# A change to a kernel

A Trainium2 kernel in Tile for eight cores. Each change is traced through the code before it is run; then its result is given, and at the end why.

## The inputs

From the reference program:

~~~python
kernel_name = 'mk_adj_resnorm_d2_adj_r2_8fed75'
_drawn_inputs = setup_float32
def setup_float32(seed: int=0):
    np.random.seed(seed)
    _w = jnp.asarray
    def _rec_inputs():
        import jax
        import jax.numpy as jnp
        _gk = jax.random.key(0)
        x = -0.0005207 + 1.001 * jax.random.normal(jax.random.fold_in(_gk, 1), (8192, 128), jnp.float32)
        _a = jax.random.bernoulli(jax.random.fold_in(_gk, 2), 0.000976562, (8192, 8192))
        _a = jnp.logical_or(_a, jnp.eye(8192, dtype=bool))
        _af = _a.astype(jnp.float32)
        _af = _af * jax.random.uniform(jax.random.fold_in(_gk, 3), (8192, 8192), jnp.float32, 0.05, 1)
        adj = _af
        return (x, adj)
    x, adj = _rec_inputs()
    def _L0_gnn_setup():
        import jax, jax.numpy as jnp
        import numpy as np
        IN_DIM = 128
        OUT_DIM = 128
        N = 8192
        key = jax.random.key(0)
        k_x, k_adj, k_w, k_b = jax.random.split(key, 4)
        x = jax.random.normal(k_x, (N, IN_DIM), dtype=jnp.float32)
        adj = jax.random.uniform(k_adj, (N, N), dtype=jnp.float32)
        bound = 1.0 / np.sqrt(2 * IN_DIM)
        W = jax.random.uniform(k_w, (OUT_DIM, 2 * IN_DIM), dtype=jnp.float32, minval=-bound, maxval=bound)
        b = jax.random.uniform(k_b, (OUT_DIM,), dtype=jnp.float32, minval=-bound, maxval=bound)
        return {'x': x, 'adj': adj, 'W': W, 'b': b}
    _L0_gnn_all = _L0_gnn_setup()
    _L0_gnn_in = {k: v for k, v in _L0_gnn_all.items() if k in ('W', 'b')}
    del _L0_gnn_all
    def _L1_gnn_setup():
        import jax, jax.numpy as jnp
        import numpy as np
        ALPHA = 0.1
        N, F = (8192, 128)
        key = jax.random.key(0)
        k1, k2, k3 = jax.random.split(key, 3)
        x = jax.random.normal(k1, (N, F), dtype=jnp.float32)
        adj = jax.random.uniform(k2, (N, N), dtype=jnp.float32)
        h = jax.random.normal(k3, (N, F), dtype=jnp.float32)
        return {'x': x, 'adj': adj, 'h': h}
    _L1_gnn_all = _L1_gnn_setup()
    _L1_gnn_in = {k: v for k, v in _L1_gnn_all.items() if k in ('h',)}
    del _L1_gnn_all
    return {'x': x, 'adj': adj, 'L0_gnn_W': _L0_gnn_in['W'], 'L0_gnn_b': _L0_gnn_in['b'], 'L1_gnn_h': _L1_gnn_in['h']}
def setup_float32(seed=0):
    import zlib
    import numpy as np
    out = dict(_drawn_inputs(seed))
    spreads = {}
    factors = {}
    for name, (base, spread) in spreads.items():
        noise = np.random.default_rng([zlib.crc32(name.encode()), seed]).standard_normal(out[name].shape)
        drawn = base * np.exp(spread * noise) if base else spread * noise
        out[name] = jnp.asarray(drawn.astype(out[name].dtype))
    for name, factor in factors.items():
        out[name] = (out[name] * factor).astype(out[name].dtype)
    return out
def setup_inputs():
    return {k: jnp.asarray(v).astype(jnp.bfloat16) for k, v in setup_float32(0).items()}
~~~

## The kernel

This version passes the check below.

~~~python
from concourse import bass, mybir
from concourse.masks import make_identity
from concourse.kernels.custom_comms.mesh import tile_mesh_allgather_device
FP = mybir.dt.float32
BF = mybir.dt.bfloat16
ALU = mybir.AluOpType
ACT = mybir.ActivationFunctionType
GROUPS = [list(range(8))]
EPS = 1e-5
def input_shard_spec():
    return {
        "adj": (("core_a", "core_b", "hbm"), None),
        "L1_gnn_h": (("core_a", "core_b", "hbm"), None),
    }
CHUNKS = [(0, 2), (2, 2), (4, 2), (6, 2)]
PLAN = {
    0: [],
    1: [],
    2: [(0, 0), (1, 0)],
    3: [(0, 1), (1, 1), (2, 0), (2, 1)],
}
def kernel(tc, ins, outs):
    nc = tc.nc
    x, adj, W, b, h = (ins[k] for k in ("x", "adj", "L0_gnn_W", "L0_gnn_b", "L1_gnn_h"))
    out = outs[0]
    pid = nc.sync.partition_id()
    NCH = len(CHUNKS)
    with (
        tc.sbuf_pool(name="const", bufs=1) as cpool,
        tc.sbuf_pool(name="wk", bufs=2) as wk,
        tc.psum_pool(name="pacc", bufs=1) as pacc,
    ):
        idb = cpool.tile([128, 128], BF, name="idb")
        make_identity(nc, idb[:])
        ones = cpool.tile([1, 128], BF, name="ones")
        nc.gpsimd.memset(ones[:], 1.0)
        epst = cpool.tile([128, 1], FP, name="epst")
        nc.gpsimd.memset(epst[:], EPS)
        wsb = cpool.tile([128, 256], BF, name="wsb")
        bsb = cpool.tile([1, 128], BF, name="bsb")
        xown = cpool.tile([128, 8, 128], BF, name="xown")
        hsb = cpool.tile([128, 8, 128], BF, name="hsb")
        h01 = cpool.tile([128, 8, 128], FP, name="h01")
        wT = cpool.tile([128, 2, 128], BF, name="wT")
        xT = cpool.tile([128, 8, 128], BF, name="xT")
        adjT = [cpool.tile([128, 32, n * 128], FP, name=f"adjT{c}") for c, (k0, n) in enumerate(CHUNKS)]
        x1all = [cpool.tile([128, 8, n, 128], BF, name=f"x1all{c}") for c, (k0, n) in enumerate(CHUNKS)]
        x1t = cpool.tile([128, 8, 128], FP, name="x1t")
        adjv = adj[:, :].rearrange("(b c k) (r g m) -> g r k c b m", c=32, k=8, g=4, m=256)
        xv = x[:, :].rearrange("(r p k) d -> p r (k d)", r=8, k=8)
        def layernorm(y, dst, n):
            st = wk.tile([128, n, 6], FP, name="st")
            mv = wk.tile([128, n, 2], FP, name="mv")
            rs = wk.tile([128, n, 1], FP, name="rs")
            for k in range(n):
                nc.vector.bn_stats(st[:, k, :], y[:, k, :])
            for k in range(n):
                nc.vector.bn_aggr(mv[:, k, :], st[:, k, :])
            nc.scalar.activation(rs[:], mv[:, :, 1:2], ACT.Sqrt, bias=epst[:])
            nc.vector.reciprocal(rs[:], rs[:])
            for k in range(n):
                nc.vector.tensor_scalar(dst[:, k, :], y[:, k, :], mv[:, k, 0:1], rs[:, k, 0:1],
                                        ALU.subtract, ALU.mult)
        acc = [pacc.tile([128, n * 128], FP, name=f"acc{c}") for c, (k0, n) in enumerate(CHUNKS)]
        def l1_unit(rc, kc):
            n = CHUNKS[rc][1]
            k0, nk = CHUNKS[kc]
            for r in range(8):
                for k in range(nk):
                    kk = k0 + k
                    av = adjT[rc][:, r * 4 + kk // 2, :].bitcast(BF).rearrange("p (i e) -> p e i", e=2)
                    nc.tensor.matmul(acc[rc][:], lhsT=x1all[kc][:, r, k, :], rhs=av[:, kk % 2, :],
                                     start=(kc == 0 and r == 0 and k == 0),
                                     stop=(kc == NCH - 1 and r == 7 and k == nk - 1))
        done = set()
        with tc.sbuf_pool(name="xp", bufs=1) as xpool, tc.sbuf_pool(name="nat", bufs=5) as npool:
            xall = xpool.tile([128, 8, 8, 128], BF, name="xall")
            for c, (k0, n) in enumerate(CHUNKS):
                hps = pacc.tile([128, n * 128], FP, name=f"hps{c}", tag="hps", bufs=2)
                for r in range(8):
                    if c == 0:
                        nc.sync.dma_start(out=xall[:, r].rearrange("p k d -> p (k d)"), in_=xv[:, r, :])
                    nt = npool.tile([128, n, 4, 256], BF, name="nat")
                    for g in range(4):
                        for k in range(n):
                            nc.sync.dma_start(out=nt[32 * g:32 * g + 32, k], in_=adjv[g, r, k0 + k])
                    nc.vector.transpose(
                        adjT[c][:, r * 4:r * 4 + 4, :].rearrange("p s (v t) -> p v s t", t=32),
                        nt[:].rearrange("p k b m -> p (k b) m").bitcast(FP).rearrange("p v (t s) -> p v s t", s=4))
                    if c == 0 and r == 0:
                        nc.scalar.dma_start(out=wsb[:], in_=W[:, :])
                        nc.scalar.dma_start(out=bsb[:], in_=b[:].unsqueeze(0))
                    if c == 0 and r == 5:
                        nc.sync.dma_start(
                            out=xown[:].rearrange("p k d -> p (k d)"),
                            in_=x[bass.ds(pid * 1024, 1024), :].rearrange("(p k) d -> p (k d)", k=8))
                        pw = pacc.tile([128, 4, 128], BF, name="pw", tag="misc", bufs=2)
                        for k in range(2):
                            nc.tensor.transpose(pw[:, k, :], wsb[:, k * 128:(k + 1) * 128], idb[:])
                        nc.scalar.copy(wT[:], pw[:, 0:2, :])
                        for gg in range(2):
                            px = pacc.tile([128, 4, 128], BF, name="px", tag="misc", bufs=2)
                            for k in range(4):
                                nc.tensor.transpose(px[:, k, :], xown[:, gg * 4 + k, :], idb[:])
                            nc.scalar.copy(xT[:, gg * 4:(gg + 1) * 4, :], px[:])
                    for k in range(8):
                        av = adjT[c][:, r * 4 + k // 2, :].bitcast(BF).rearrange("p (i e) -> p e i", e=2)
                        nc.tensor.matmul(hps[:], lhsT=xall[:, r, k, :], rhs=av[:, k % 2, :],
                                         start=(r == 0 and k == 0), stop=(r == 7 and k == 7))
                if c == 0:
                    nc.sync.dma_start(out=hsb[:].rearrange("p k d -> p (k d)"),
                                      in_=h[:, :].rearrange("(p k) d -> p (k d)", k=8))
                    nc.gpsimd.tensor_scalar(h01[:], hsb[:], 0.1, None, ALU.mult)
                hT = wk.tile([128, n * 128], BF, name="hT")
                nc.scalar.copy(hT[:], hps[:])
                wp = pacc.tile([128, n, 128], FP, name="wp", tag="misc", bufs=2)
                for k in range(n):
                    nc.tensor.matmul(wp[:, k, :], lhsT=xT[:, k0 + k, :], rhs=wT[:, 0, :], start=True, stop=False)
                    nc.tensor.matmul(wp[:, k, :], lhsT=ones[:], rhs=bsb[:], start=False, stop=False)
                    nc.tensor.matmul(wp[:, k, :], lhsT=hT[:, k * 128:(k + 1) * 128], rhs=wT[:, 1, :], start=False, stop=True)
                y = wk.tile([128, n, 128], FP, name="y")
                nc.vector.scalar_tensor_tensor(y[:], wp[:], 0.0, xown[:, k0:k0 + n, :], ALU.max, ALU.add)
                x1 = wk.tile([128, n, 128], BF, name="x1")
                layernorm(y, x1, n)
                nc.gpsimd.tensor_add(x1t[:, k0:k0 + n, :], h01[:, k0:k0 + n, :], x1[:])
                tile_mesh_allgather_device(tc, x1all[c][:].rearrange("p r k d -> p r (k d)"),
                                           x1[:].rearrange("p k d -> p (k d)"), "R p f -> S p R f",
                                           replica_groups=GROUPS)
                for u in PLAN[c]:
                    l1_unit(*u)
                    done.add(u)
        with tc.sbuf_pool(name="og", bufs=1) as opool:
            for kc in range(NCH - 1):
                for rc in range(NCH):
                    if (rc, kc) not in done:
                        l1_unit(rc, kc)
            ov = out[:, :].rearrange("(r p k) d -> p r (k d)", r=8, k=8)
            for c, (k0, n) in enumerate(CHUNKS):
                l1_unit(c, NCH - 1)
                oT = wk.tile([128, n * 128], BF, name="oT")
                nc.scalar.mul(oT[:], acc[c][:], 0.9)
                op = pacc.tile([128, n, 128], BF, name="op", tag="misc", bufs=2)
                for k in range(n):
                    nc.tensor.transpose(op[:, k, :], oT[:, k * 128:(k + 1) * 128], idb[:])
                y = wk.tile([128, n, 128], FP, name="y")
                nc.vector.tensor_add(y[:], op[:], x1t[:, k0:k0 + n, :])
                o = wk.tile([128, n, 128], BF, name="o")
                layernorm(y, o, n)
                og = opool.tile([128, 8, n, 128], BF, name=f"og{c}")
                tile_mesh_allgather_device(tc, og[:].rearrange("p r k d -> p r (k d)"),
                                           o[:].rearrange("p k d -> p (k d)"), "R p f -> S p R f",
                                           replica_groups=GROUPS)
                nc.sync.dma_start(out=ov[:, :, k0 * 128:(k0 + n) * 128], in_=og[:].rearrange("p r k d -> p r (k d)"))
~~~

## The check

Each version is built for the chip and then run in the instruction-level simulator with its race detector on. The run must end, and the outputs must be finite and agree with the reference within bounds. A version can fail by a data race, a semaphore race, a deadlock, NaN or inf, wrong values, a read of memory that it has not written, or a refusal by the build. The simulator fills memory that was never written with NaN and refuses most reads of bytes that still belong to an earlier tile. Tile gives a tile its slot at its first write; tiles of one tag take their slots in the order in which the code first writes them, while other ready work may be reordered; a deadlock over slots is found when the kernel is built.

## Change 1, to the kernel above

~~~diff
--- before.py
+++ after.py
@@ -1,3 +1,4 @@
+from collections import deque
 from concourse import bass, mybir
 from concourse.masks import make_identity
 from concourse.kernels.custom_comms.mesh import tile_mesh_allgather_device
@@ -5,30 +6,27 @@
 BF = mybir.dt.bfloat16
 ALU = mybir.AluOpType
 ACT = mybir.ActivationFunctionType
+ENG = mybir.EngineType
 GROUPS = [list(range(8))]
 EPS = 1e-5
+NCH = 4
+L1_PER_PIECE = 5
+X1_LAG = 5
 def input_shard_spec():
     return {
         "adj": (("core_a", "core_b", "hbm"), None),
         "L1_gnn_h": (("core_a", "core_b", "hbm"), None),
     }
-CHUNKS = [(0, 2), (2, 2), (4, 2), (6, 2)]
-PLAN = {
-    0: [],
-    1: [],
-    2: [(0, 0), (1, 0)],
-    3: [(0, 1), (1, 1), (2, 0), (2, 1)],
-}
 def kernel(tc, ins, outs):
     nc = tc.nc
     x, adj, W, b, h = (ins[k] for k in ("x", "adj", "L0_gnn_W", "L0_gnn_b", "L1_gnn_h"))
     out = outs[0]
     pid = nc.sync.partition_id()
-    NCH = len(CHUNKS)
     with (
         tc.sbuf_pool(name="const", bufs=1) as cpool,
         tc.sbuf_pool(name="wk", bufs=2) as wk,
         tc.psum_pool(name="pacc", bufs=1) as pacc,
+        tc.manual_schedule(engines={ENG.PE, ENG.DVE, ENG.Activation, ENG.SP}),
     ):
         idb = cpool.tile([128, 128], BF, name="idb")
         make_identity(nc, idb[:])
@@ -36,19 +34,26 @@
         nc.gpsimd.memset(ones[:], 1.0)
         epst = cpool.tile([128, 1], FP, name="epst")
         nc.gpsimd.memset(epst[:], EPS)
+        warm = cpool.tile([128, 1], FP, name="warm")
+        nc.scalar.activation(warm[:], epst[:], ACT.Sqrt, bias=epst[:])
         wsb = cpool.tile([128, 256], BF, name="wsb")
         bsb = cpool.tile([1, 128], BF, name="bsb")
         xown = cpool.tile([128, 8, 128], BF, name="xown")
         hsb = cpool.tile([128, 8, 128], BF, name="hsb")
-        h01 = cpool.tile([128, 8, 128], FP, name="h01")
         wT = cpool.tile([128, 2, 128], BF, name="wT")
         xT = cpool.tile([128, 8, 128], BF, name="xT")
-        adjT = [cpool.tile([128, 32, n * 128], FP, name=f"adjT{c}") for c, (k0, n) in enumerate(CHUNKS)]
-        x1all = [cpool.tile([128, 8, n, 128], BF, name=f"x1all{c}") for c, (k0, n) in enumerate(CHUNKS)]
+        adjT = [cpool.tile([128, 32, 256], FP, name=f"adjT{c}") for c in range(NCH)]
+        x1all = [cpool.tile([128, 8, 2, 128], BF, name=f"x1all{c}") for c in range(NCH)]
         x1t = cpool.tile([128, 8, 128], FP, name="x1t")
-        adjv = adj[:, :].rearrange("(b c k) (r g m) -> g r k c b m", c=32, k=8, g=4, m=256)
+        adjv = adj[:, :].rearrange("(c v q) (r g m) -> g q r c v m", c=32, v=8, g=4, m=256)
         xv = x[:, :].rearrange("(r p k) d -> p r (k d)", r=8, k=8)
-        def layernorm(y, dst, n):
+        def slots(t, q):
+            return t[:].rearrange("p (h k) d -> p k h d", h=2)[:, q]
+        def evac(ps, name, scale):
+            t = wk.tile([128, 2, 32, 4], BF, name=name)
+            nc.scalar.mul(t[:], ps[:].rearrange("p (v2 h c) -> p h c v2", h=2, c=32), scale)
+            return t[:].rearrange("p h c v -> p h (c v)")
+        def ln_stats(y, n=2):
             st = wk.tile([128, n, 6], FP, name="st")
             mv = wk.tile([128, n, 2], FP, name="mv")
             rs = wk.tile([128, n, 1], FP, name="rs")
@@ -57,43 +62,70 @@
             for k in range(n):
                 nc.vector.bn_aggr(mv[:, k, :], st[:, k, :])
             nc.scalar.activation(rs[:], mv[:, :, 1:2], ACT.Sqrt, bias=epst[:])
+            return mv, rs
+        def ln_norm(y, mv, rs, dst, n=2):
             nc.vector.reciprocal(rs[:], rs[:])
             for k in range(n):
                 nc.vector.tensor_scalar(dst[:, k, :], y[:, k, :], mv[:, k, 0:1], rs[:, k, 0:1],
                                         ALU.subtract, ALU.mult)
-        acc = [pacc.tile([128, n * 128], FP, name=f"acc{c}") for c, (k0, n) in enumerate(CHUNKS)]
+        acc = [pacc.tile([128, 256], FP, name=f"acc{c}") for c in range(NCH)]
+        def mov(c, r, k):
+            return adjT[c][:, r * 4 + k // 2, :].bitcast(BF).rearrange("p (i e) -> p e i", e=2)[:, k % 2, :]
+        l1q = deque()
         def l1_unit(rc, kc):
-            n = CHUNKS[rc][1]
-            k0, nk = CHUNKS[kc]
             for r in range(8):
-                for k in range(nk):
-                    kk = k0 + k
-                    av = adjT[rc][:, r * 4 + kk // 2, :].bitcast(BF).rearrange("p (i e) -> p e i", e=2)
-                    nc.tensor.matmul(acc[rc][:], lhsT=x1all[kc][:, r, k, :], rhs=av[:, kk % 2, :],
-                                     start=(kc == 0 and r == 0 and k == 0),
-                                     stop=(kc == NCH - 1 and r == 7 and k == nk - 1))
-        done = set()
-        with tc.sbuf_pool(name="xp", bufs=1) as xpool, tc.sbuf_pool(name="nat", bufs=5) as npool:
+                for hh in range(2):
+                    l1q.append((rc, kc, r, hh))
+        def l1_run(n):
+            while n and l1q:
+                rc, kc, r, hh = l1q.popleft()
+                nc.tensor.matmul(acc[rc][:], lhsT=x1all[kc][:, r, hh, :], rhs=mov(rc, r, kc + 4 * hh),
+                                 start=(kc == 0 and r == 0 and hh == 0),
+                                 stop=(kc == NCH - 1 and r == 7 and hh == 1))
+                n -= 1
+        st8 = {}
+        def epi_w(c):
+            hT = evac(st8["hps"], "hT", 1.0)
+            wp = pacc.tile([128, 2, 128], FP, name="wp", tag="misc", bufs=2)
+            for hh in range(2):
+                nc.tensor.matmul(wp[:, hh, :], lhsT=xT[:, c + 4 * hh, :], rhs=wT[:, 0, :], start=True, stop=False)
+                nc.tensor.matmul(wp[:, hh, :], lhsT=ones[:], rhs=bsb[:], start=False, stop=False)
+                nc.tensor.matmul(wp[:, hh, :], lhsT=hT[:, hh, :], rhs=wT[:, 1, :], start=False, stop=True)
+            st8["wp"] = wp
+        def epi_a(c):
+            y = wk.tile([128, 2, 128], FP, name="y")
+            nc.vector.scalar_tensor_tensor(y[:], st8["wp"][:], 0.0, slots(xown, c), ALU.max, ALU.add)
+            st8["ln"] = (y, *ln_stats(y))
+        def epi_b(c):
+            x1 = wk.tile([128, 2, 128], BF, name="x1")
+            ln_norm(*st8["ln"], x1)
+            tile_mesh_allgather_device(tc, x1all[c][:].rearrange("p r k d -> p r (k d)"),
+                                       x1[:].rearrange("p k d -> p (k d)"), "R p f -> S p R f",
+                                       replica_groups=GROUPS)
+            nc.gpsimd.tensor_add(slots(x1t, c), slots(x1t, c), x1[:])
+        with tc.sbuf_pool(name="xp", bufs=1) as xpool, tc.sbuf_pool(name="nat", bufs=6) as npool:
             xall = xpool.tile([128, 8, 8, 128], BF, name="xall")
-            for c, (k0, n) in enumerate(CHUNKS):
-                hps = pacc.tile([128, n * 128], FP, name=f"hps{c}", tag="hps", bufs=2)
+            for c in range(NCH):
+                hps = pacc.tile([128, 256], FP, name="hps", tag="hps", bufs=2)
                 for r in range(8):
                     if c == 0:
                         nc.sync.dma_start(out=xall[:, r].rearrange("p k d -> p (k d)"), in_=xv[:, r, :])
-                    nt = npool.tile([128, n, 4, 256], BF, name="nat")
+                    nt = npool.tile([128, 8, 256], BF, name="nat")
                     for g in range(4):
-                        for k in range(n):
-                            nc.sync.dma_start(out=nt[32 * g:32 * g + 32, k], in_=adjv[g, r, k0 + k])
+                        nc.sync.dma_start(out=nt[32 * g:32 * g + 32], in_=adjv[g, c, r])
                     nc.vector.transpose(
                         adjT[c][:, r * 4:r * 4 + 4, :].rearrange("p s (v t) -> p v s t", t=32),
-                        nt[:].rearrange("p k b m -> p (k b) m").bitcast(FP).rearrange("p v (t s) -> p v s t", s=4))
-                    if c == 0 and r == 0:
-                        nc.scalar.dma_start(out=wsb[:], in_=W[:, :])
-                        nc.scalar.dma_start(out=bsb[:], in_=b[:].unsqueeze(0))
-                    if c == 0 and r == 5:
+                        nt[:].bitcast(FP).rearrange("p v (t s) -> p v s t", s=4))
+                    for k in range(8):
+                        nc.tensor.matmul(hps[:], lhsT=xall[:, r, k, :], rhs=mov(c, r, k),
+                                         start=(r == 0 and k == 0), stop=(r == 7 and k == 7))
+                    if c == 0 and r == 3:
+                        nc.sync.dma_start(out=wsb[:], in_=W[:, :])
+                        nc.sync.dma_start(out=bsb[:], in_=b[:].unsqueeze(0))
                         nc.sync.dma_start(
                             out=xown[:].rearrange("p k d -> p (k d)"),
                             in_=x[bass.ds(pid * 1024, 1024), :].rearrange("(p k) d -> p (k d)", k=8))
+                    if c == 0 and r == 6:
                         pw = pacc.tile([128, 4, 128], BF, name="pw", tag="misc", bufs=2)
                         for k in range(2):
                             nc.tensor.transpose(pw[:, k, :], wsb[:, k * 128:(k + 1) * 128], idb[:])
@@ -103,51 +135,46 @@
                             for k in range(4):
                                 nc.tensor.transpose(px[:, k, :], xown[:, gg * 4 + k, :], idb[:])
                             nc.scalar.copy(xT[:, gg * 4:(gg + 1) * 4, :], px[:])
-                    for k in range(8):
-                        av = adjT[c][:, r * 4 + k // 2, :].bitcast(BF).rearrange("p (i e) -> p e i", e=2)
-                        nc.tensor.matmul(hps[:], lhsT=xall[:, r, k, :], rhs=av[:, k % 2, :],
-                                         start=(r == 0 and k == 0), stop=(r == 7 and k == 7))
-                if c == 0:
-                    nc.sync.dma_start(out=hsb[:].rearrange("p k d -> p (k d)"),
-                                      in_=h[:, :].rearrange("(p k) d -> p (k d)", k=8))
-                    nc.gpsimd.tensor_scalar(h01[:], hsb[:], 0.1, None, ALU.mult)
-                hT = wk.tile([128, n * 128], BF, name="hT")
-                nc.scalar.copy(hT[:], hps[:])
-                wp = pacc.tile([128, n, 128], FP, name="wp", tag="misc", bufs=2)
-                for k in range(n):
-                    nc.tensor.matmul(wp[:, k, :], lhsT=xT[:, k0 + k, :], rhs=wT[:, 0, :], start=True, stop=False)
-                    nc.tensor.matmul(wp[:, k, :], lhsT=ones[:], rhs=bsb[:], start=False, stop=False)
-                    nc.tensor.matmul(wp[:, k, :], lhsT=hT[:, k * 128:(k + 1) * 128], rhs=wT[:, 1, :], start=False, stop=True)
-                y = wk.tile([128, n, 128], FP, name="y")
-                nc.vector.scalar_tensor_tensor(y[:], wp[:], 0.0, xown[:, k0:k0 + n, :], ALU.max, ALU.add)
-                x1 = wk.tile([128, n, 128], BF, name="x1")
-                layernorm(y, x1, n)
-                nc.gpsimd.tensor_add(x1t[:, k0:k0 + n, :], h01[:, k0:k0 + n, :], x1[:])
-                tile_mesh_allgather_device(tc, x1all[c][:].rearrange("p r k d -> p r (k d)"),
-                                           x1[:].rearrange("p k d -> p (k d)"), "R p f -> S p R f",
-                                           replica_groups=GROUPS)
-                for u in PLAN[c]:
-                    l1_unit(*u)
-                    done.add(u)
+                    if c == 1 and r == 3:
+                        nc.sync.dma_start(out=hsb[:].rearrange("p k d -> p (k d)"),
+                                          in_=h[:, :].rearrange("(p k) d -> p (k d)", k=8))
+                        nc.gpsimd.tensor_scalar(x1t[:], hsb[:], 0.1, None, ALU.mult)
+                    if c > 0:
+                        if r == 0:
+                            epi_w(c - 1)
+                            epi_a(c - 1)
+                            for kc in range(c - 1):
+                                l1_unit(c - 1, kc)
+                        if r == 1:
+                            epi_b(c - 1)
+                        if r == X1_LAG:
+                            for rc in range(c):
+                                l1_unit(rc, c - 1)
+                        l1_run(L1_PER_PIECE)
+                    st8["hps"] = hps if r == 7 else st8.get("hps")
+            epi_w(NCH - 1)
+            epi_a(NCH - 1)
+            epi_b(NCH - 1)
+            for kc in range(NCH - 1):
+                l1_unit(NCH - 1, kc)
+            l1_run(10000)
         with tc.sbuf_pool(name="og", bufs=1) as opool:
-            for kc in range(NCH - 1):
-                for rc in range(NCH):
-                    if (rc, kc) not in done:
-                        l1_unit(rc, kc)
-            ov = out[:, :].rearrange("(r p k) d -> p r (k d)", r=8, k=8)
-            for c, (k0, n) in enumerate(CHUNKS):
+            ov = out[:, :].rearrange("(r p h k) d -> k p r h d", r=8, k=4, h=2)
+            for c in range(NCH):
                 l1_unit(c, NCH - 1)
-                oT = wk.tile([128, n * 128], BF, name="oT")
-                nc.scalar.mul(oT[:], acc[c][:], 0.9)
-                op = pacc.tile([128, n, 128], BF, name="op", tag="misc", bufs=2)
-                for k in range(n):
-                    nc.tensor.transpose(op[:, k, :], oT[:, k * 128:(k + 1) * 128], idb[:])
-                y = wk.tile([128, n, 128], FP, name="y")
-                nc.vector.tensor_add(y[:], op[:], x1t[:, k0:k0 + n, :])
-                o = wk.tile([128, n, 128], BF, name="o")
-                layernorm(y, o, n)
-                og = opool.tile([128, 8, n, 128], BF, name=f"og{c}")
+                l1_run(10000)
+                oT = evac(acc[c], "oT", 0.9)
+                op = pacc.tile([128, 2, 128], BF, name="op", tag="misc", bufs=2)
+                for hh in range(2):
+                    nc.tensor.transpose(op[:, hh, :], oT[:, hh, :], idb[:])
+                y = wk.tile([128, 2, 128], FP, name="y")
+                nc.vector.tensor_add(y[:], op[:], slots(x1t, c))
+                mv, rs = ln_stats(y)
+                o = wk.tile([128, 2, 128], BF, name="o")
+                ln_norm(y, mv, rs, o)
+                og = opool.tile([128, 8, 2, 128], BF, name=f"og{c}")
                 tile_mesh_allgather_device(tc, og[:].rearrange("p r k d -> p r (k d)"),
                                            o[:].rearrange("p k d -> p (k d)"), "R p f -> S p R f",
                                            replica_groups=GROUPS)
-                nc.sync.dma_start(out=ov[:, :, k0 * 128:(k0 + n) * 128], in_=og[:].rearrange("p r k d -> p r (k d)"))
+                for hh in range(2):
+                    nc.sync.dma_start(out=ov[c, :, :, hh, :], in_=og[:, :, hh, :])
~~~

### Trace

1. The diff in order:
 - Imports and constants: `deque`, `ENG`, `NCH = 4`, `L1_PER_PIECE = 5`, `X1_LAG = 5`. `CHUNKS` and `PLAN` go.
 - `tc.manual_schedule` for PE, DVE, Activation and SP.
 - New `warm` tile. `h01` goes.
 - `adjv` becomes `(c v q)`, and helpers `slots` and `evac` are added.
 - Layernorm is split into `ln_stats` and `ln_norm`.
 - `l1_unit` now queues, and `l1_run` issues matmuls into `acc`.
 - `epi_w`, `epi_a` and `epi_b` hold the epilogue. `epi_b` does an in-place add on `x1t`.
 - `nat` has 6 buffers of `[128, 8, 256]`, with four DMAs each.
 - W, b and xown loads move to c=0, r=3, and their transposes to r=6.
 - The h load and the 0.1 scaling move to c=1, r=3, and now write `x1t`.
 - The epilogue of c-1 runs at r=0 and r=1 of c.
 - Tail: `evac`, `slots`, new `ov`, two output DMAs.

2. Row mapping. Local row = 32c + 4v + q. The DVE transpose of block (v, s) puts fp32 pair (t, s) at partition 32g+t, column 32v+c. Source column = r·1024 + 256g + 8t + 2s + e, so `mov(c, r, k)` with s=k//2, e=k%2 pairs with `xall[:, r, k]` at partition 32g+t. `evac` reads v = 2·v2 + h and writes j = 4c+v2, so row = 32c + 8·v2 + 4h + q = 8j + (4h+q). This is the k=q+4h slot of `xown` and `xT`. Example: c=1, v=3, q=2 is row 46; v2=1, h=1, j=5, k=6, and 8·5+6=46. `ov[c, :, :, hh, :]` uses the same split. The mapping is right.

3. New operands. `evac` is a ScalarE read of fp32 PSUM with three free dims, written as bf16 to SBUF; both are legal. `warm` reads `epst` after its memset. `slots` is a strided SBUF view, used on VectorE and GpSimd. GpSimd touches no PSUM: `x1t`, `hsb` and `x1` are all SBUF.

4. PSUM. acc takes 4 banks, `hps` 2, `misc` 2, total 8. Does `hps` deadlock in manual order? At c=1, r=0 the eight matmuls into `hps` 1 go to the second slot, then `epi_w(0)` reads `st8["hps"]`. That name was set at c=0, r=7, and at c=1, r=0 `st8.get("hps")` keeps it. Tile 2 takes the first slot at c=2, r=0, after that read has been issued. No cycle. `misc` takes pw, px, px at r=6, each evacuated by a copy before the slot is needed again; `wp` follows.

5. Space. Const: idb 256 + ones 256 + wsb 512 + bsb 256 + xown 2048 + hsb 2048 + wT 512 + xT 2048 = 7936; adjT 131072; x1all 16384; x1t 4096; small tiles about 64. That gives 159552. `wk`: four bf16 tags of 512 × 2 = 4096, y 2048, statistics about 288, so 6432. xall 16384 and nat 6 × 4096 = 24576. Total 206944 against about 212,800. The removed `h01` (4096) pays for the sixth `nat` buffer. Staging inside the gather helper is not printed.

6. L1 order. c=1, r=5 queues (0,0). c=2, r=0 queues (1,0); r=5 queues (0,1),(1,1). c=3, r=0 queues (2,0),(2,1); r=5 queues (0,2),(1,2),(2,2). After the loop come (3,0),(3,1),(3,2), then (c,3) in the tail. The queue is FIFO, so for each rc, kc=0 with r=0, hh=0 comes first and carries `start`; the last, kc=3, r=7, hh=1, carries `stop`. Each unit has 16 matmuls and each acc gets 64. Each acc has its own bank, so interleaving with `hps` clears no other group's `has_written` bits: the Trainium skill (PSUM) limits that clear to one 2 KiB bank.

7. The `wp` groups: hh=0 is finished with all three matmuls before hh=1 issues its `start`. The second clear drops bits but leaves the data of hh=0, which nothing adds to any more.

8. Does `x1t` have its 0.1·h before the first add? Formerly `h01` was written at the end of c=0, before `tensor_add(x1t..., h01..., x1)`. Now the writer is `nc.gpsimd.tensor_scalar(x1t[:], hsb[:], 0.1, None, ALU.mult)` under `if c == 1 and r == 3`. The reader is `nc.gpsimd.tensor_add(slots(x1t, c), slots(x1t, c), x1[:])` in `epi_b`. Run by hand:
 - c=0, all r: neither branch runs.
 - c=1, r=0: `epi_w(0)`, `epi_a(0)`.
 - c=1, r=1: `epi_b(0)` reads `slots(x1t, 0)`, that is `x1t[:, 0]` and `x1t[:, 4]`.
 - c=1, r=3: `x1t` is written for the first time in full.
 Nothing earlier writes `x1t`; the only lines naming it are its `cpool.tile` call, the add, the scaling and the tail read. The add at r=1 therefore reads bytes never written.

9. Could scheduling bring the scaling forward? GpSimd is outside the manual set, but the scaling writes bytes that the add reads and writes, and it is traced later. Dependencies tracked from trace order keep it behind the add. The read precedes the write on every schedule.

10. What follows the bad read. If the read were let through, the add would give NaN in slots 0 and 4, then the scaling at r=3 would overwrite all of `x1t`. If the run went on, chunk 0 would hold 0.1·h without x1, and the output rows with k=0 and 4 would be finite and wrong. For c=2 the add comes at r=1 after the scaling, so chunks 1, 2 and 3 are right.

11. Other moved reads. `wsb`, `bsb` and `xown` are written at c=0, r=3 and read from r=6. `hsb` is loaded just before its scaling. `x1all[kc]` is gathered in `epi_b` at r=1, and `l1_unit` with that kc is queued at r=5 or later. For (3,0) to (3,2) the gathers are earlier in trace order. `st8["ln"]` is set in `epi_a` and consumed in `epi_b`, with y, mv and rs from two-buffer tags with no newer tile between. `og` opens after the `xp` and `nat` pools close.

12. Weighing: mapping, banks, space and L1 grouping hold. The one fault is certain: at c=1, r=1, `epi_b(0)` reads `x1t` two pieces before its first write. The unwritten read is met first; the lost x1 term in chunk 0 would come after it. The forecast is a failure by a read of never-written memory, with NaN on the way or wrong values as its later forms.

Verdict before the run: it reads memory that it has not written, or goes out of bounds (chance of passing: 3 in 100).

### Result

The version read memory that it had not written, or went out of bounds.

~~~text
concourse.bass_interp.WorkerFailure: Worker process crashed during simulation: 1 (exit code 1), 8 (exit code 1)
Worker 1 raised RuntimeError: Attempt to read data for sbuf tensor x1t_132 (id: 24) accessed memory that's uninitialized
(The other workers' errors are in this exception's `raised`, and on stderr.)
~~~

## Trying a fix

Step 8 already found this fault. The uninitialized `x1t_132` of worker 1 is `x1t`, which `epi_b(0)` reads at c=1, r=1. The branch condition `c == 1 and r == 3` is at fault; r == 0 puts the scaling ahead of the add and keeps the load in chunk 1.

~~~diff
--- before.py
+++ after.py
@@ -136,5 +136,5 @@
                                 nc.tensor.transpose(px[:, k, :], xown[:, gg * 4 + k, :], idb[:])
                             nc.scalar.copy(xT[:, gg * 4:(gg + 1) * 4, :], px[:])
-                    if c == 1 and r == 3:
+                    if c == 1 and r == 0:
                         nc.sync.dma_start(out=hsb[:].rearrange("p k d -> p (k d)"),
                                           in_=h[:, :].rearrange("(p k) d -> p (k d)", k=8))
~~~

The h load and the full write of `x1t` are now traced one piece before `epi_b(0)`, so the first add reads 0.1·h and no later scaling overwrites it. No tile, bank or byte is added. The h load follows four `nat` loads on SP, whose slot belonged to a tile with its transpose already issued, so no cycle appears. A remaining risk is a fault later in the manual order or the tail, which the first run never reached. The traced mapping and groups make a pass likely. Chance of passing: 87 in 100.

The patched version passed the check.

The run confirms that the one-line patch passes the check; the patched version was not run on a chip. The patch cures the fault, because the add now finds its initial value. It gives up three pieces of lateness for the h load and scaling. The code shows another place: calling `epi_b` at r=4 would follow the scaling at r=3 and still precede the units queued at r=5.

## Why change 1 failed

The rule that decides the case is that an add may not read bytes never written, and the stated check gives it. Before the change, the add took its 0.1·h from a separate `h01`, scaled just ahead of it at the end of c=0, and only wrote `x1t`.

A chip would be harmed too, by the code's own order (not run): the add would take leftover bytes, then the scaling would overwrite all of `x1t`, so chunk 0 would lose its x1 term.

The trace in hindsight. Step 8 decided it, by running c=1 at r=0, r=1 and r=3 and listing the lines that name `x1t`; step 9 closed the escape by reordering. One figure is slightly high. Step 5 puts the statistics tiles at "about 288"; with slots padded to 32 bytes per partition, `st`, `mv` and `rs` take (64 + 32 + 32) × 2 = 256, so the total is 206912 instead of 206944 and still fits. The total leaves out the unprinted staging of the gather helper, as step 5 says; the patched version passes with the same tiles, so space, the row mapping, the bank count and the L1 grouping hold under the check.

To carry over. When a separate operand is folded into an in-place accumulate and its initialising write moves into a conditional piece of a software pipeline, run the loop indices to the first accumulate and confirm that the initialising write is traced earlier.
